# Reordering the attention, group-norm and router steps within each batch iteration on the Scalar, Vector and Tensor engines

A Trainium2 kernel in raw Bass, reviewed for correctness before it was run.

## The reference

~~~python
import numpy as np
import jax
import jax.numpy as jnp
def _softmax(x, axis=-1):
    return jax.nn.softmax(x, axis=axis)
def _gelu(x):
    return jax.nn.gelu(x, approximate=True)
def _silu(x):
    return jax.nn.silu(x)
def _sigmoid(x):
    return jax.nn.sigmoid(x)
def _layernorm(x, axis=-1, eps=1e-05):
    m = jnp.mean(x, axis=axis, keepdims=True)
    v = jnp.var(x, axis=axis, keepdims=True)
    return (x - m) / jnp.sqrt(v + eps)
def _scatter_add(tgt, idx, src, axis=0):
    return tgt.at[idx].add(src)
def _segment_sum(src, seg, n):
    return jax.ops.segment_sum(src, seg, n)
kernel_name = 'mk_early_fusion_d1_tok_img768_r4_2cabc1'
def setup_inputs(seed: int=0):
    np.random.seed(seed)
    _w = jnp.asarray
    def _rec_inputs():
        import jax
        import jax.numpy as jnp
        _rk = jax.random.key(seed)
        x = -0.000222058 + 0.999998 * jax.random.normal(jax.random.fold_in(_rk, 1), (8, 3, 96, 96), jnp.float32)
        txt = 0.00051943 + 0.577438 * jax.random.normal(jax.random.fold_in(_rk, 2), (8, 512, 192), jnp.float32)
        return (x, txt)
    x, txt = _rec_inputs()
    def _L0_tok_setup():
        import jax, jax.numpy as jnp
        import numpy as np
        PATCH = 16
        EMBED = 192
        key = jax.random.key(seed)
        k1, k2, k3 = jax.random.split(key, 3)
        B, C, H, W_ = (32, 3, 128, 128)
        patch_dim = C * PATCH * PATCH
        images = jax.random.normal(k1, (B, C, H, W_), dtype=jnp.float32)
        bound = 1.0 / np.sqrt(patch_dim)
        W = jax.random.uniform(k2, (EMBED, patch_dim), dtype=jnp.float32, minval=-bound, maxval=bound)
        b = jax.random.uniform(k3, (EMBED,), dtype=jnp.float32, minval=-bound, maxval=bound)
        return {'images': images, 'W': W, 'b': b}
    _L0_tok_all = _L0_tok_setup()
    _L0_tok_in = {k: v for k, v in _L0_tok_all.items() if k in ('W', 'b')}
    del _L0_tok_all
    def _L0_attn_setup():
        import jax, jax.numpy as jnp
        import numpy as np
        D_MODEL = 192
        NUM_HEADS = 3
        HEAD_DIM = D_MODEL // NUM_HEADS
        GN_EPS = 1e-05
        def _xavier(key, shape, gain=0.5):
            fan_in, fan_out = (shape[1], shape[0])
            a = gain * np.sqrt(6.0 / (fan_in + fan_out))
            return jax.random.uniform(key, shape, jnp.float32, -a, a)
        key = jax.random.key(seed)
        ks = jax.random.split(key, 5)
        x = jax.random.normal(ks[0], (4, 512, D_MODEL), jnp.float32)
        Wq = _xavier(ks[1], (D_MODEL, D_MODEL))
        Wk = _xavier(ks[2], (D_MODEL, D_MODEL))
        Wv = _xavier(ks[3], (D_MODEL, D_MODEL))
        Wo = _xavier(ks[4], (D_MODEL, D_MODEL))
        gammas = jnp.array([0.9, 0.95, 0.99], jnp.float32)
        gn_weight = jnp.ones((D_MODEL,), jnp.float32)
        gn_bias = jnp.zeros((D_MODEL,), jnp.float32)
        return {'x': x, 'Wq': Wq, 'Wk': Wk, 'Wv': Wv, 'Wo': Wo, 'gammas': gammas, 'gn_weight': gn_weight, 'gn_bias': gn_bias}
    _L0_attn_all = _L0_attn_setup()
    _L0_attn_in = {k: v for k, v in _L0_attn_all.items() if k in ('Wq', 'Wk', 'Wv', 'Wo', 'gammas', 'gn_weight', 'gn_bias')}
    del _L0_attn_all
    def _L0_ffn_setup():
        import jax, jax.numpy as jnp
        import numpy as np
        N_EMBD = 192
        EXPERT_SIZES = [(8, 128), (8, 256)]
        TOP_K = 8
        NORM_TOPK_PROB = True
        EXPERT_WIDTHS = []
        for cnt, w in EXPERT_SIZES:
            EXPERT_WIDTHS += [w] * cnt
        EXPERT_OFFSETS = np.concatenate([[0], np.cumsum(EXPERT_WIDTHS)]).astype(np.int64)
        NUM_EXPERTS = len(EXPERT_WIDTHS)
        TOTAL_WIDTH = int(EXPERT_OFFSETS[-1])
        key = jax.random.key(seed)
        k1, k2, k3, k4 = jax.random.split(key, 4)
        x = jax.random.normal(k1, (1, 512, N_EMBD), dtype=jnp.float32)
        router_w = jax.random.normal(k2, (NUM_EXPERTS, N_EMBD), dtype=jnp.float32) * 0.02
        w1 = jnp.clip(jax.random.normal(k3, (N_EMBD, TOTAL_WIDTH), dtype=jnp.float32) * 0.02, -0.06, 0.06)
        w2 = jnp.clip(jax.random.normal(k4, (TOTAL_WIDTH, N_EMBD), dtype=jnp.float32) * 0.02, -0.06, 0.06)
        return {'x': x, 'router_w': router_w, 'w1': w1, 'w2': w2}
    _L0_ffn_all = _L0_ffn_setup()
    _L0_ffn_in = {k: v for k, v in _L0_ffn_all.items() if k in ('router_w', 'w1', 'w2')}
    del _L0_ffn_all
    return {'x': x, 'txt': txt, 'L0_tok_W': _L0_tok_in['W'], 'L0_tok_b': _L0_tok_in['b'], 'L0_attn_Wq': _L0_attn_in['Wq'], 'L0_attn_Wk': _L0_attn_in['Wk'], 'L0_attn_Wv': _L0_attn_in['Wv'], 'L0_attn_Wo': _L0_attn_in['Wo'], 'L0_attn_gammas': _L0_attn_in['gammas'], 'L0_attn_gn_weight': _L0_attn_in['gn_weight'], 'L0_attn_gn_bias': _L0_attn_in['gn_bias'], 'L0_ffn_router_w': _L0_ffn_in['router_w'], 'L0_ffn_w1': _L0_ffn_in['w1'], 'L0_ffn_w2': _L0_ffn_in['w2']}
def reference(x, txt, L0_tok_W, L0_tok_b, L0_attn_Wq, L0_attn_Wk, L0_attn_Wv, L0_attn_Wo, L0_attn_gammas, L0_attn_gn_weight, L0_attn_gn_bias, L0_ffn_router_w, L0_ffn_w1, L0_ffn_w2):
    import jax
    import jax.numpy as jnp
    def _L0_tok_ref(images, W, b):
        import jax, jax.numpy as jnp
        import numpy as np
        PATCH = 16
        EMBED = 192
        B, C, H, Wd = images.shape
        nh, nw = (H // PATCH, Wd // PATCH)
        p = images.reshape(B, C, nh, PATCH, nw, PATCH)
        p = p.transpose(0, 2, 4, 1, 3, 5).reshape(B, nh * nw, C * PATCH * PATCH)
        return jnp.einsum('bnd,ed->bne', p, W) + b
    def _L0_attn_ref(x, Wq, Wk, Wv, Wo, gammas, gn_weight, gn_bias):
        import jax, jax.numpy as jnp
        import numpy as np
        D_MODEL = 192
        NUM_HEADS = 3
        HEAD_DIM = D_MODEL // NUM_HEADS
        GN_EPS = 1e-05
        def _xavier(key, shape, gain=0.5):
            fan_in, fan_out = (shape[1], shape[0])
            a = gain * np.sqrt(6.0 / (fan_in + fan_out))
            return jax.random.uniform(key, shape, jnp.float32, -a, a)
        B, L, D = x.shape
        H = gammas.shape[0]
        hd = D // H
        q = (x @ Wq.T).reshape(B, L, H, hd)
        k = (x @ Wk.T).reshape(B, L, H, hd)
        v = (x @ Wv.T).reshape(B, L, H, hd)
        scores = jnp.einsum('blhe,bmhe->bhlm', q, k) / jnp.sqrt(jnp.float32(hd))
        pos = jnp.arange(L)
        diff = pos[None, :] - pos[:, None]
        mask = diff >= 0
        dclip = jnp.maximum(diff, 0).astype(jnp.float32)
        decay = jnp.where(mask, gammas[:, None, None] ** dclip, 0.0)
        scores = scores * decay[None]
        weights = jax.nn.softmax(scores, axis=-1)
        o = jnp.einsum('bhlm,bmhe->blhe', weights, v)
        mean = o.mean(axis=(1, 3), keepdims=True)
        var = o.var(axis=(1, 3), keepdims=True)
        o = (o - mean) / jnp.sqrt(var + GN_EPS)
        y = o.reshape(B, L, D) * gn_weight + gn_bias
        return y @ Wo.T
    def _L0_ffn_ref(x, router_w, w1, w2):
        import jax, jax.numpy as jnp
        import numpy as np
        N_EMBD = 192
        EXPERT_SIZES = [(8, 128), (8, 256)]
        TOP_K = 8
        NORM_TOPK_PROB = True
        EXPERT_WIDTHS = []
        for cnt, w in EXPERT_SIZES:
            EXPERT_WIDTHS += [w] * cnt
        EXPERT_OFFSETS = np.concatenate([[0], np.cumsum(EXPERT_WIDTHS)]).astype(np.int64)
        NUM_EXPERTS = len(EXPERT_WIDTHS)
        TOTAL_WIDTH = int(EXPERT_OFFSETS[-1])
        B, S, D = x.shape
        xt = x.reshape(-1, D)
        T = xt.shape[0]
        logits = jnp.einsum('td,ed->te', xt, router_w)
        probs = jax.nn.softmax(logits, axis=-1)
        topk_w, topk_idx = jax.lax.top_k(probs, TOP_K)
        if NORM_TOPK_PROB:
            topk_w = topk_w / jnp.sum(topk_w, axis=-1, keepdims=True)
        comb = jnp.zeros((T, NUM_EXPERTS), dtype=xt.dtype)
        comb = comb.at[jnp.arange(T)[:, None], topk_idx].add(topk_w)
        out = jnp.zeros_like(xt)
        for e in range(NUM_EXPERTS):
            off = int(EXPERT_OFFSETS[e])
            wd = EXPERT_WIDTHS[e]
            h = jax.nn.gelu(xt @ w1[:, off:off + wd])
            out = out + comb[:, e:e + 1] * (h @ w2[off:off + wd, :])
        return out.reshape(B, S, D)
    h = _L0_tok_ref(x, L0_tok_W, L0_tok_b)
    h = jnp.concatenate([h, txt], axis=1)
    h = h + _L0_attn_ref(_layernorm(h, axis=-1), L0_attn_Wq, L0_attn_Wk, L0_attn_Wv, L0_attn_Wo, L0_attn_gammas, L0_attn_gn_weight, L0_attn_gn_bias)
    h = h + _L0_ffn_ref(_layernorm(h, axis=-1), L0_ffn_router_w, L0_ffn_w1, L0_ffn_w2)
    return h
_drawn_inputs = setup_inputs
def setup_inputs(seed=0):
    import zlib
    import numpy as np
    out = dict(_drawn_inputs(seed))
    spreads = {'L0_attn_gn_weight': (1.0, 0.2), 'L0_attn_gn_bias': (0.0, 0.1)}
    factors = {'L0_ffn_router_w': 4.151, 'L0_ffn_w1': 2.967, 'L0_ffn_w2': 2.931}
    for name, (base, spread) in spreads.items():
        noise = np.random.default_rng([zlib.crc32(name.encode()), seed]).standard_normal(out[name].shape)
        drawn = base * np.exp(spread * noise) if base else spread * noise
        out[name] = jnp.asarray(drawn.astype(out[name].dtype))
    for name, factor in factors.items():
        out[name] = (out[name] * factor).astype(out[name].dtype)
    return out
~~~

## The kernel before

This version passed the check below.

Parts that the change does not touch are left out, as marked.

~~~python
from contextlib import ExitStack
import concourse.bass as bass
from concourse import mybir
F32 = mybir.dt.float32
F32R = mybir.dt.float32r
ALU = mybir.AluOpType
ACT = mybir.ActivationFunctionType
AX = mybir.AxisListType
P = 128
B = 8
D = 192
IMG = 36
TXT = 512
L = IMG + TXT
NT = -(-L // P)
LAST = L - (NT - 1) * P
HALF = L // 2
H = 3
HD = D // H
KT = 6
EPS = 1e-5
NEG = -3.0e38
SUMS = 64
KEY_LAST = SUMS + NT - 1
LX = (NT - 1) * P + KEY_LAST
WIDTH = [LX - I * P for I in range(NT)]
OFF = [sum(WIDTH[:I]) for I in range(NT)]
PW = sum(WIDTH)
E = 16
EW = [128] * 8 + [256] * 8
TILE_E = [e for e in range(E) for _ in range(EW[e] // P)]
NW = len(TILE_E)
LAST_OF = [max(k for k in range(NW) if TILE_E[k] == e) for e in range(E)]
TOPK = 8
W1_SHARE = NW * P // B
W2_PART = NW // 4
CREDIT = 1
QK_W, V_W, O_W, R_W = 512, 256, D, E
AW = QK_W + V_W + O_W + R_W
DECAY_L = 127 + L + 1
# ... lines 41 to 44 left out
def early_fusion(nc, patches, txt, tok_w, tok_b, gammas, gn_w, gn_b, attn_w, w1, w2, out):
    ctx = ExitStack()
    phase_a, staging = ExitStack(), ExitStack()
    def sb(name, shape, dt=F32, scope=ctx):
        return scope.enter_context(nc.sbuf_tensor(name, shape, dt))
    def sem(name):
        return ctx.enter_context(nc.semaphore(name))
    with ctx:
        h = sb("h", [P, B, NT, D])
        ident = sb("ident", [P, P])
        ps = ctx.enter_context(nc.psum_tensor("ps", [P, 8, 512], F32))
# ... lines 56 to 124 left out
        decay_rows = nc.dram_tensor("decay_rows", [H, P * DECAY_L], F32).ap()
        x2_dram = nc.dram_tensor("x2_dram", [B, P, 3 * L], F32).ap()
        comb_dram = nc.dram_tensor("comb_dram", [B, E, L], F32).ap()
# ... lines 128 to 137 left out
        v_done, v_copied = sem("v_done"), sem("v_copied")
        s_done, decayed, nm_ready = sem("s_done"), sem("decayed"), sem("nm_ready")
        exp_done, den_ready, probs_ready = sem("exp_done"), sem("den_ready"), sem("probs_ready")
        probs_scaled = sem("probs_scaled")
        pt_done, pt_copied = sem("pt_done"), sem("pt_copied")
        o_done, o_copied = sem("o_done"), sem("o_copied")
        gn_part, gn_sum, gn_var, gn_rstd = sem("gn_part"), sem("gn_sum"), sem("gn_var"), sem("gn_rstd")
        y_coeff, y_hi, y_lo = sem("y_coeff"), sem("y_hi"), sem("y_lo")
        wo_done, wo_added, ln2_var, xn2_ready = sem("wo_done"), sem("wo_added"), sem("ln2_var"), sem("xn2_ready")
        x2t_done, x2_hi, x2_lo, x2_stored = sem("x2t_done"), sem("x2_hi"), sem("x2_lo"), sem("x2_stored")
# ... lines 148 to 169 left out
        def tokens(ap, b, I):
            return ap[:rows(I), bass.ds(b, 1), I, :].rearrange("p a d -> p (a d)")
        @block.sync
        def _(sp):
# ... lines 174 to 262 left out
        def _(pool):
# ... lines 264 to 287 left out
            def halve_w1(b):
# ... lines 289 to 300 left out
                last.then_inc(w1_split, 1)
            rstd_of(0, ln1_var, rstd, mv, veps, nmr, ln1_rstd)
            twice(0, ln1_normed, xn, xn_ready)
            pool.wait_ge(ld_gn, 32)
            def gn_coefficients(t):
                pool.wait_ge(gn_var, nth(t, 1, 1))
                pool.tensor_tensor(grstd[:, :], gvar[:, :], neg_half[:, 0:2], ALU.pow)
                pool.drain()
                pool.tensor_tensor(gscale[:, :], grstd[:, :], gnw[:, :], ALU.mult)
                pool.drain()
                pool.tensor_tensor(gsub[:, :], gtot[:, :, 0], gscale[:, :], ALU.mult)
                pool.drain()
                pool.tensor_tensor(gshift[:, :], gnb[:, :], gsub[:, :], ALU.subtract).then_inc(y_coeff, 1)
            def second_norm(u):
                rstd_of(u, ln2_var, rstdb, mvb, vepsb, nmrb, ln2_rstd)
                twice(u, ln2_normed, xn2, xn2_ready)
            def body(b, tail, router, more):
                if router:
                    second_norm(b - 2)
                if more:
                    rstd_of(b + 1, ln1_var, rstd, mv, veps, nmr, ln1_rstd)
                halve_w1(b)
                if tail:
                    gn_coefficients(b - 1)
                if more:
                    twice(b + 1, ln1_normed, xn, xn_ready)
            iterations(pool, body)
            gn_coefficients(B - 1)
# ... lines 329 to 342 left out
        def _(sc_eng):
            a = sc_eng
            def copy(dst, src):
                return a.activation(dst, src, ACT.Copy)
            a.wait_ge(ld_aw, 16)
            copy(aw_hi[:, :, :], aw_raw[:, :, :]).then_inc(aw_hi_ready, 1)
            a.wait_ge(emb_done, 1)
            a.activation(emb[:, 0, :], ps[:, 0, 0:B * IMG], ACT.Identity, bias=tokb[:, 0:1])
            a.activation(emb[0:HD, 1, :], ps[0:HD, 1, 0:B * IMG], ACT.Identity, bias=tokb[0:HD, 1:2]).then_inc(emb_copied, 1)
            def norm_apply(b, rs, nmean, rs_ready, dst, normed):
                a.wait_ge(rs_ready, nth(b, 1, 1))
                for I in range(NT):
                    r = rows(I)
                    last = a.activation(dst[:r, I, 0:D], tokens(h, b, I), ACT.Identity, bias=nmean[:r, I:I + 1],
                                        scale=rs[:r, I:I + 1])
                last.then_inc(normed, 1)
            def x_hi(b):
# ... lines 360 to 363 left out
            def halves(bank):
                return ps[:, bank:bank + 2, 0:HALF]
            def two(ap):
                return ap.rearrange("p (a n) -> p a n", a=2)
            def scale_probs(b):
                a.wait_ge(den_ready, nth(b, 1, 1))
                for I in range(2):
                    t = pr[0][:, OFF[I]:OFF[I] + WIDTH[I]]
                    last = a.activation(t, t, ACT.Copy, scale=inv_den[0][:, I:I + 1])
                last.then_inc(probs_scaled, 1)
            def qk_round(b, tiles):
                for i, (dst, bank) in enumerate(((q01_hi, 6), (k01_hi, 4), (q2, 0), (k2_hi, 2))):
                    if i not in tiles:
                        continue
                    a.wait_ge(qk_done, nth(b, 4, i + 1))
                    copy(two(dst[:, :]), halves(bank)).then_inc(qk_hi, 1)
            def v_copy(b, parts):
                for i, (bank, t0, n) in enumerate(((5, 0, 2), (4, 2, 2), (3, 4, 1))):
                    if i not in parts:
                        continue
                    r = P if n == 2 else KEY_LAST
                    a.wait_ge(v_done, nth(b, 3, i + 1))
                    src = ps[:r, bank, 0:256 * n].rearrange("p (t d) -> p t d", t=n)
                    copy(v[:r, t0:t0 + n, 0:HD], src[:, :, 0:HD])
                    copy(v[:r, t0:t0 + n, P + HD:3 * P], src[:, :, HD:256]).then_inc(v_copied, 1)
            def exps(b, hh, tiles=range(NT)):
                s = hh % 2
                if hh == 0 and not (isinstance(b, int) and b == 0):
                    a.wait_ge(pt_done, nth(b - 1, 4 * H, 4 * H))
                for I in tiles:
                    if I == 0:
                        a.wait_ge(nm_ready, nth(b, 2 * H, 2 * hh + 1))
                    elif I == 1:
                        a.wait_ge(nm_ready, nth(b, 2 * H, 2 * hh + 2))
                        a.activation(zero_score[s][:, :], nm[s][:, :], ACT.Exp)
                    r = rows(I)
                    cols = slice(OFF[I], OFF[I] + WIDTH[I])
                    last = a.activation(pr[s][:r, cols], sc[s][:r, cols], ACT.Exp, bias=nm[s][:r, I:I + 1],
                                        accum_out=row_sum[s][:r, I:I + 1])
                    if I == NT - 1:
                        last.then_inc(exp_done, 1)
            def pt_copy(b, hh, groups=(0, 1, 2, 3)):
                for g in groups:
                    a.wait_ge(pt_done, nth(b, 4 * H, 4 * hh + g + 1))
                    if g == 0:
                        last = copy(pt[:KEY_LAST, 0, :], ps[:KEY_LAST, 5, :])
                    elif g == 1:
                        copy(pt[:KEY_LAST, 1, 0:LAST], ps[:KEY_LAST, 4, 0:LAST])
                        last = copy(pt[:, 1, 64:64 + 3 * P], ps[:, 4, 64:64 + 3 * P])
                    elif g == 2:
                        last = copy(pt[:, 2, :], ps[:, 5, :])
                    else:
                        last = copy(pt[:, 3, 0:3 * P], ps[:, 4, 0:3 * P])
                    last.then_inc(pt_copied, 1)
            def o_copy(b, i):
                a.wait_ge(o_done, nth(b, 2, i + 1))
                if i == 0 and not (isinstance(b, int) and b == 0):
                    a.wait_ge(y_lo, nth(b - 1, 2, 1))
                tail = 64 * i
                copy(ot[:, i, 0:512], ps[:, 6, :])
                copy(ot[:, i, 512:L], ps[:, 7, tail:tail + LAST]).then_inc(o_copied, 1)
            def y_round(t, parts=(0, 1)):
                if 0 in parts:
                    a.wait_ge(y_coeff, nth(t, 1, 1))
                for i in parts:
                    dst = (y01_hi, y2)[i]
                    a.activation(dst[:, :], ot[:, i, :], ACT.Identity, bias=gshift[:, i:i + 1], scale=gscale[:, i:i + 1])
                    a.activation(ot[:, i, :], ot[:, i, :], ACT.Identity, bias=gshift[:, i:i + 1],
                                 scale=gscale[:, i:i + 1]).then_inc(y_hi, 1)
            def x2_round(t, bank):
                a.wait_ge(x2t_done, nth(t, 3, 1))
                a.wait_ge(x2_stored, CREDIT + 16 * t)
                copy(x2[:, 0, 512:L], ps[:, bank, X2_AT:X2_AT + LAST])
                copy(x2[:, 2, 512:L], ps[:, bank, X2_AT + 64:X2_AT + 64 + LAST]).then_inc(x2_hi, 1)
                a.wait_ge(x2t_done, nth(t, 3, 2))
                copy(x2[:, 0, 0:512], ps[:, 6, :]).then_inc(x2_hi, 1)
                a.wait_ge(x2t_done, nth(t, 3, 3))
                copy(x2[:, 2, 0:512], ps[:, 7, :]).then_inc(x2_hi, 1)
            def logits_copy(t):
                a.wait_ge(lg_done, nth(t, 1, 1))
                copy(lt[:, 0:L].rearrange("p (a n) -> p a n", a=2), ps[0:E, 6:8, 0:HALF]).then_inc(lt_copied, 1)
            def logits_exp(t):
                a.wait_ge(l_sub, nth(t, 1, 1))
                a.activation(lexp[:, :, :], lsub[:, :, :], ACT.Exp).then_inc(l_exp, 1)
            def comb_copy(t, bank):
                a.wait_ge(ct_done, nth(t, 1, 1))
                a.wait_ge(ct_stored, CREDIT + 16 * t)
                copy(ct[:, 0:512], ps[0:E, bank, :])
                copy(ct[:, 512:NT * P], ps[0:E, bank + 1, 0:P]).then_inc(ct_copied, 1)
            def body(b, tail, router, more):
                t, u = b - 1, b - 2
                qk_round(b, (0,))
                if tail:
                    scale_probs(t)
                qk_round(b, (1, 2, 3))
                if tail:
                    pt_copy(t, 2)
                if router:
                    norm_apply(u, rstdb, nmrb, ln2_rstd, xn2, ln2_normed)
                exps(b, 0, (0,))
                if tail:
                    o_copy(t, 1)
                exps(b, 0, (1, 2, 3, 4))
                if router:
                    x2_round(u, 1)
                exps(b, 1, (0,))
                v_copy(b, (0,))
                exps(b, 1, (1,))
                v_copy(b, (1,))
                exps(b, 1, (2,))
                v_copy(b, (2,))
                exps(b, 1, (3, 4))
                if router:
                    logits_copy(u)
                pt_copy(b, 0)
                if router:
                    logits_exp(u)
                if more:
                    norm_apply(b + 1, rstd, nmr, ln1_rstd, xn, ln1_normed)
                pt_copy(b, 1, (0, 1))
                if tail:
                    y_round(t, (0,))
                pt_copy(b, 1, (2, 3))
                if tail:
                    y_round(t, (1,))
                exps(b, 2, (0,))
                o_copy(b, 0)
                if not more:
                    exps(b, 2, (1, 2, 3, 4))
                if router:
                    comb_copy(u, 4 if more else 0)
                if more:
                    x_hi(b + 1)
                if more:
                    exps(b, 2, (1, 2, 3, 4))
            def drain(t, u):
                scale_probs(t)
                pt_copy(t, 2)
                o_copy(t, 1)
                y_round(t)
                norm_apply(u, rstdb, nmrb, ln2_rstd, xn2, ln2_normed)
                x2_round(u, 4)
                norm_apply(t, rstdb, nmrb, ln2_rstd, xn2, ln2_normed)
                logits_copy(u)
                logits_exp(u)
                x2_round(t, 4)
                logits_copy(t)
                comb_copy(u, 0)
                logits_exp(t)
                comb_copy(t, 4)
            for s in (x2_stored, ct_stored, ct_copied):
                a.sem_inc(s, CREDIT)
            norm_apply(0, rstd, nmr, ln1_rstd, xn, ln1_normed)
            x_hi(0)
            iterations(a, body)
            drain(B - 1, B - 2)
            end_of_phase_a(a)
            copy(w2_hi[:, 0:W2_PART, :], w2_first[:, :, 0:P])
            copy(w2_r[:, 0:W2_PART, :], w2_first[:, :, P:256]).then_inc(w2_hi_ready, 1)
            def gelu(b, k):
                a.wait_ge(up_done, nth(b, NW, k + 1))
                if k >= 3 or not isinstance(b, int) or b:
                    a.wait_ge(act_lo_ready, nth(b, NW, k - 2))
                a.activation(act[k % 3][:, :, :], ps[:, 2 * (k % 2):2 * (k % 2) + 2, 0:HALF],
                             ACT.Gelu_apprx_tanh).then_inc(gelu_done, 1)
            def act_round(b, k):
                a.wait_ge(gated, nth(b, NW, k + 1))
                if k >= 3 or not isinstance(b, int) or b:
                    a.wait_ge(down_done, nth(b, NW, k - 2))
                copy(act_hi[k % 3][:, :, :], act[k % 3][:, :, :]).then_inc(act_hi_ready, 1)
# ... lines 534 to 557 left out
        def _(dve):
# ... lines 559 to 573 left out
            dve.memset(mv[:, :, :], 1.0)
            dve.memset(xn[:, NT - 1, :], 0.0)
            dve.wait_ge(aw_hi_ready, 1)
            dve.tensor_tensor(aw_lo[:, :, :], aw_raw[:, :, :], aw_hi[:, :, :], ALU.subtract).then_inc(aw_lo_ready, 1)
# ... lines 578 to 589 left out
            def image_tokens(i):
                return dve.tensor_copy(h[0:IMG, 2 * i:2 * i + 2, 0, :],
                                       ps[0:IMG, 2 + i, 0:2 * D].rearrange("p (b d) -> p b d", b=2))
            dve.wait_ge(ld_h0, 16 * NT)
# ... lines 594 to 604 left out
            for I in range(NT):
                dve.memset(lower_count[:, I:I + 1], float((P - 1) * I))
            def score_padding():
                for t in (0, 1):
                    dve.memset(sc[t][:, :], NEG)
# ... lines 610 to 614 left out
            def sub(dst, src, hi):
                return dve.tensor_tensor(dst, src, hi, ALU.subtract)
            def halves(bank, p0=0):
                return ps[p0:P, bank:bank + 2, 0:HALF]
            def two(ap):
                return ap.rearrange("p (a n) -> p a n", a=2)
            def x_ext(b):
                for i, bank in enumerate((0, 2)):
# ... lines 623 to 633 left out
            def qk_rest(b, tiles):
                for i, (dst, hi, bank) in enumerate(((q01_lo, q01_hi, 6), (k01_lo, k01_hi, 4), (q2, q2, 0), (k2_lo, k2_hi, 2))):
                    if i not in tiles:
                        continue
                    p0 = HD if dst is q2 else 0
                    dve.wait_ge(qk_hi, nth(b, 4, i + 1))
                    sub(two(dst[p0:P, :]), halves(bank, p0), two(hi[p0:P, :])).then_inc(qk_lo, 1)
            def apply_decay(b, hh):
                s = hh % 2
                for I in range(NT):
# ... lines 644 to 652 left out
                    else:
                        src = ps[:r, 3, S_AT[I]:S_AT[I] + n]
                    dve.tensor_tensor_reduce(out=dst, in0=src, in1=tab, scale=1.0 / 8, scalar=0.0 if I else NEG,
                                             op0=ALU.mult, op1=ALU.max,
                                             accum_out=mx[s][:r, I:I + 1]).then_inc(decayed, 1)
                    if I in (0, NT - 1):
                        dve.drain()
                        cols = slice(0, 1) if I == 0 else slice(1, NT)
                        dve.tensor_scalar(nm[s][:, cols], mx[s][:, cols], -1.0, None, ALU.mult).then_inc(nm_ready, 1)
            def normalise(b, hh):
                s = hh % 2
                dve.wait_ge(exp_done, nth(b, H, hh + 1))
# ... lines 665 to 676 left out
            def gn_partial(t):
                dve.wait_ge(o_copied, nth(t, 2, 2))
                for i in range(2):
                    for j in range(2):
                        dve.bn_stats(gst[:, i, 6 * j:6 * j + 6], ot[:, i, j * HALF:(j + 1) * HALF])
                dve.drain()
                for i in range(2):
# ... lines 684 to 697 left out
            def y_rest(t):
                for i, (p0, lo, hi) in enumerate(((0, y01_lo, y01_hi), (HD, y2, y2))):
                    dve.wait_ge(y_hi, nth(t, 2, i + 1))
                    sub(lo[p0:P, :], ot[p0:P, i, :], hi[p0:P, :]).then_inc(y_lo, 1)
            def add_attention(t, banks, parts=(0, 1, 2)):
                for i in parts:
                    bank, t0, n = banks[i], 2 * i, (2, 2, 1)[i]
                    r = P if n == 2 else LAST
# ... lines 706 to 721 left out
            def wide(ap, n):
                return ap.unsqueeze(2).broadcast_to([P, NT, n])
            def router_shift(t):
                dve.wait_ge(lgn_done, nth(t, 1, 1))
# ... lines 726 to 728 left out
                dve.tensor_tensor(lsub[:, :, :], logits, wide(lmax[:, :], E), ALU.subtract).then_inc(l_sub, 1)
            def router_choose(t):
                dve.wait_ge(l_exp, nth(t, 1, 1))
                apart(dve, "dve")
# ... lines 733 to 735 left out
                for I in range(NT):
                    dve.match_replace(left[:, I, :], top[:, I, :], lexp[:, I, :], -1.0)
                dve.tensor_reduce(tsum[:, :], top[:, :, :], AX.X, ALU.add)
                dve.drain()
                dve.reciprocal(tinv[:, :], tsum[:, :])
                dve.tensor_scalar(left[:, :, :], left[:, :, :], 0.0, None, ALU.is_lt)
                dve.drain()
                dve.tensor_tensor(chosen[:, :, :], left[:, :, :], lexp[:, :, :], ALU.mult)
                dve.drain()
                dve.tensor_tensor(comb[:, :, :], chosen[:, :, :], wide(tinv[:, :], E), ALU.mult).then_inc(comb_ready, 1)
            def body(b, tail, router, more):
                t, u = b - 1, b - 2
                if isinstance(b, int) and b == 0:
                    dve.wait_ge(ld_h, 16 * NT)
                qk_rest(b, (0,))
                if router:
                    norm_parts(u, st6b, (0, 1))
                qk_rest(b, (1,))
                if router:
                    norm_parts(u, st6b, (2, 3, 4))
                qk_rest(b, (2, 3))
                if router:
                    dve.drain()
                    norm_join(st6b, mvb, vepsb, ln2_var)
                if isinstance(b, int) and b == 0:
                    dve.wait_ge(ld_decay, 16)
                apply_decay(b, 0)
                if more:
                    norm_stats(b + 1, st6, mv, veps, ln1_var)
                apply_decay(b, 1)
                if router:
                    x2_rest(u, 1)
                normalise(b, 0)
                if tail:
                    gn_partial(t)
                normalise(b, 1)
                if tail:
                    gn_variance(t)
                if router:
                    router_shift(u)
                apply_decay(b, 2)
                if router:
                    router_choose(u)
                if tail:
                    y_rest(t)
                if more:
                    x_ext(b + 1)
                    if tail:
                        add_attention(t, (6, 7, 4), (0,))
                    x_lo(b + 1, (0,))
                    if tail:
                        add_attention(t, (6, 7, 4), (1,))
                    x_lo(b + 1, (1,))
                    if tail:
                        add_attention(t, (6, 7, 4), (2,))
                normalise(b, 2)
                if not more:
                    add_attention(t, (6, 7, 3))
            def drain(t, u):
                gn_partial(t)
                gn_variance(t)
                norm_stats(u, st6b, mvb, vepsb, ln2_var)
                y_rest(t)
                add_attention(t, (0, 1, 3))
                dve.wait_ge(ln2_rstd, nth(u, 1, 1))
                norm_stats(t, st6b, mvb, vepsb, ln2_var)
                x2_rest(u, 4)
                router_shift(u)
                x2_rest(t, 4)
                router_choose(u)
                router_shift(t)
                router_choose(t)
            x_ext(0)
            x_lo(0)
            score_padding()
            iterations(dve, body)
            drain(B - 1, B - 2)
            end_of_phase_a(dve)
            dve.wait_ge(w2_hi_ready, 1)
            sub(w2_lo[:, 0:W2_PART, :], w2_first[:, :, 0:P], w2_hi[:, 0:W2_PART, :])
            sub(w2_r[:, 0:W2_PART, HD:P], w2_first[:, :, P + HD:256], w2_r[:, 0:W2_PART, HD:P]).then_inc(w2_lo_ready, 1)
            def weigh(b, k):
                e = TILE_E[k]
                dve.wait_ge(gelu_done, nth(b, NW, k + 1))
                dve.wait_ge(ld_gate[e % 4], 16 * (b * (E // 4) + e // 4 + 1))
                dve.tensor_tensor(act[k % 3][:, :, :], act[k % 3][:, :, :], gate[e % 4][:, :, :],
                                  ALU.mult).then_inc(gated, 1)
            def act_rest(b, k):
                dve.wait_ge(act_hi_ready, nth(b, NW, k + 1))
                sub(act_lo[k % 3][:, :, :], act[k % 3][:, :, :], act_hi[k % 3][:, :, :]).then_inc(act_lo_ready, 1)
            def ffn(b, more):
                weigh(b, 2)
                for k in range(2, NW - 1):
                    weigh(b, k + 1)
                    act_rest(b, k)
                if more:
                    weigh(b + 1, 0)
                act_rest(b, NW - 1)
                if more:
                    act_rest(b + 1, 0)
                dve.wait_ge(down_done, nth(b, NW, NW))
                dve.tensor_copy(out_r[:, :].rearrange("p (a n) -> p a n", a=2), ps[:, 6:8, 0:HALF]).then_inc(acc_r_copied, 1)
                if more:
                    weigh(b + 1, 1)
                dve.wait_ge(outt_done, nth(b, 1, 1))
# ... lines 841 to 865 left out
        def _(pe):
            def mm(dst, w, x, start, stop):
                return pe.matmul(dst, w, x, start=start, stop=stop)
            def series(dst, pairs):
                for i, (w, x) in enumerate(pairs):
                    last = mm(dst, w, x, i == 0, i == len(pairs) - 1)
                return last
            for k in range(KT):
                if k == 0:
# ... lines 875 to 888 left out
            def weights(c0, c1):
                return aw_hi[:, 0, c0:c1], aw_lo[:, 0, c0:c1], aw_hi[:, 1, c0:c1], aw_lo[:, 1, c0:c1]
            def x_transpose(b):
                pe.wait_ge(xn_ready, nth(b, 1, 1))
                if not isinstance(b, int) or b:
                    pe.wait_ge(decayed, nth(b - 1, NT * H, NT * H))
                for c in range(2):
                    for I in range(NT):
                        r = rows(I)
                        bank, at = (2 * c, I * P) if I < NT - 1 else (2 * c + 1, 0)
                        last = pe.transpose(ps[:, bank, at:at + r], xn[:r, I, c * P:(c + 1) * P], ident[:r, :r])
                    last.then_inc(xt_done, 1)
            def qk(b, tail, router):
# ... lines 902 to 916 left out
            def values(b, tail):
                ah, al, bh, bl = weights(QK_W, QK_W + V_W)
                for I in range(NT):
# ... lines 920 to 924 left out
                    if I == NT - 1:
                        pe.wait_ge(decayed, nth(b, NT * H, 2 * NT))
                    r = P if I < NT - 1 else KEY_LAST
                    c = slice(I * P, I * P + r)
# ... lines 929 to 933 left out
            def scores(b, hh, tail, router):
# ... lines 935 to 940 left out
                for I in range(NT):
                    if hh == 0 and I < 2:
                        pe.wait_ge(qk_lo, nth(b, 4, 3 + I))
                    elif hh and I in (0, 1, 2):
                        k = (hh - 1) * NT + (1, 2, NT)[I]
                        pe.wait_ge(decayed, nth(b, NT * H, k))
                        if hh == 2 and I == 1 and router:
                            pe.wait_ge(l_sub, nth(b - 2, 1, 1))
                        if hh == 2 and I == 1 and tail:
                            pe.wait_ge(gn_var, nth(b - 1, 1, 1))
                        if hh == 2 and I == 2:
                            pe.wait_ge(v_copied, nth(b, 3, 3))
                    r, n = rows(I), L - P * I
                    q = slice(I * P, I * P + r)
                    if I == 0:
                        parts = [(ps[:, 0, 0:HALF], 0, HALF), (ps[:, 1, 0:HALF], HALF, L)]
                    elif I == 1:
                        parts = [(ps[:, 2, 0:n], P, L)]
                    else:
                        parts = [(ps[:r, 3, S_AT[I]:S_AT[I] + n], I * P, L)]
                    for dst, m0, m1 in parts:
                        last = series(dst, [(a_[g, q], b_[g, m0:m1]) for a_, b_ in pairs])
                    if I in (0, 1, 4):
                        last.then_inc(s_done, 1)
            def gn_sums(t, head):
                if head:
                    pe.wait_ge(decayed, nth(t + 1, NT * H, NT + 2))
                pe.wait_ge(gn_part, nth(t, 1, 1))
                mm(ps[:, 2, GN_AT:GN_AT + 4], head_mean[:, :], gmv[:, :, :].rearrange("p i k -> p (i k)"), True, True).then_inc(gn_sum, 1)
            def project(t, last_free, banks):
                ah, al, bh, bl = weights(QK_W + V_W, QK_W + V_W + O_W)
                pe.wait_ge(y_lo, nth(t, 2, 2))
                for I in range(NT):
# ... lines 974 to 978 left out
                    last = series(ps[:r, bank, at:at + D],
                                  [(y01_hi[:, c], ah), (y01_hi[:, c], al), (y01_lo[:, c], ah), (y2[:, c], bh), (y2[:, c], bl)])
                    if I in (1, 3, 4):
                        last.then_inc(wo_done, 1)
            def probs_transpose(b, hh, groups=(0, 1, 2, 3)):
                s = hh % 2
                def tile(dst, I, J):
                    n = P if J < NT - 1 else KEY_LAST
                    r, at = rows(I), OFF[I] + (J - I) * P
                    return pe.transpose(dst, pr[s][:r, at:at + n], ident[:r, :r])
                for g in groups:
                    if g == 0:
# ... lines 991 to 1042 left out
            def logits_transpose(u, head):
                pe.wait_ge(lt_copied, nth(u, 1, 1))
                if head:
                    pe.wait_ge(decayed, nth(u + 2, NT * H, NT + 2))
                apart(pe, "pe")
                for I in range(NT):
                    at = LG_AT + I * E
                    last = pe.transpose(ps[:, 2, at:at + E], lt[:, I * P:(I + 1) * P], ident[0:E, 0:E])
                last.then_inc(lgn_done, 1)
            def comb_transpose(u, first):
                pe.wait_ge(comb_ready, nth(u, 1, 1))
                for I in range(NT):
                    bank, at = (first, I * P) if I < NT - 1 else (first + 1, 0)
                    last = pe.transpose(ps[0:E, bank, at:at + P], comb[:, I, :], ident[:, :])
                last.then_inc(ct_done, 1)
            def body(b, tail, router, more):
                t, u = b - 1, b - 2
                qk(b, tail, router)
                if tail:
                    pe.wait_ge(qk_lo, nth(b, 4, 2))
                    probs_transpose(t, 2, (0, 1))
                scores(b, 0, tail, router)
                if tail:
                    probs_transpose(t, 2, (2, 3))
                    pe.wait_ge(qk_lo, nth(b, 4, 1))
                    attend(t, 2)
                scores(b, 1, tail, router)
                if router:
                    pe.wait_ge(o_copied, nth(t, 2, 2))
                    pe.wait_ge(decayed, nth(b, NT * H, NT + 1))
                    x2_transpose(u, 1)
                values(b, tail)
                if router:
                    logits(u)
                pe.wait_ge(v_copied, nth(b, 3, 3))
                probs_transpose(b, 0, (0, 1))
                if router:
                    logits_transpose(u, True)
                if tail:
                    gn_sums(t, True)
                probs_transpose(b, 0, (2, 3))
                if tail and not router:
                    pe.wait_ge(o_copied, nth(t, 2, 2))
                attend(b, 0)
                pe.wait_ge(pt_copied, nth(b, 4 * H, 4))
                probs_transpose(b, 1, (0, 1))
                scores(b, 2, tail, router)
                probs_transpose(b, 1, (2, 3))
                attend(b, 1)
                if more:
                    x_transpose(b + 1)
                if router:
                    comb_transpose(u, 4 if more else 0)
                if tail and more:
                    pe.wait_ge(o_copied, nth(b, 2, 1))
                    project(t, (ct_copied, CREDIT + nth(u, 1, 1)) if router else None, (6, 7, 4))
            def drain(t, u):
                pe.wait_ge(o_copied, nth(t, 2, 1))
                project(u, None, (6, 7, 3))
                probs_transpose(t, 2)
                pe.wait_ge(wo_added, nth(u, 3, 3))
                attend(t, 2)
                gn_sums(t, False)
                pe.wait_ge(ct_copied, CREDIT + nth(u - 1, 1, 1))
                project(t, None, (0, 1, 3))
                pe.wait_ge(o_copied, nth(t, 2, 2))
                x2_transpose(u, 4)
                logits(u)
                pe.wait_ge(gn_var, nth(t, 1, 1))
                logits_transpose(u, False)
                x2_transpose(t, 4)
                logits(t)
                pe.wait_ge(wo_added, nth(t, 3, 3))
                comb_transpose(u, 0)
                pe.wait_ge(l_sub, nth(u, 1, 1))
                logits_transpose(t, False)
                comb_transpose(t, 4)
            x_transpose(0)
            iterations(pe, body)
            drain(B - 1, B - 2)
            end_of_phase_a(pe)
            pe.wait_ge(w1_split, B)
            def up(b, k, parts=(0, 1)):
                if k == 0 and 0 in parts:
                    pe.wait_ge(ld_x2, 16 * (b + 1))
                if k >= 2 or not isinstance(b, int) or b:
                    pe.wait_ge(gelu_done, nth(b, NW, k - 1))
                w = slice(k * P, (k + 1) * P)
                for n in parts:
                    def x(c):
                        return x2_all[:, bass.ds(b, 1), c, n * HALF:(n + 1) * HALF].rearrange("p a n -> p (a n)")
                    last = series(ps[:, 2 * (k % 2) + n, 0:HALF],
                                  [(w1_hi[:, 0, w], x(0)), (w1_lo[:, 0, w], x(0)), (w1_hi[:, 0, w], x(1)),
                                   (w1_hi[:, 1, w], x(2)), (w1_lo[:, 1, w], x(2))])
                if 1 in parts:
                    last.then_inc(up_done, 1)
            def down(b, k):
# ... lines 1140 to 1145 left out
                hi, lo = act_hi[k % 3], act_lo[k % 3]
                if k == 0 and (not isinstance(b, int) or b):
                    pe.wait_ge(out_ready, nth(b - 1, 2, 1))
                for n in range(2):
                    mm(ps[:, 4 + n, 0:HALF], w2_hi[:, k, :], hi[:, n, :], first, False)
                    mm(ps[:, 4 + n, 0:HALF], w2_lo[:, k, :], hi[:, n, :], False, False)
                    mm(ps[:, 4 + n, 0:HALF], w2_hi[:, k, :], lo[:, n, :], False, last_k)
                if k == 0 and (not isinstance(b, int) or b):
                    pe.wait_ge(out_ready, nth(b - 1, 2, 2))
                for n in range(2):
# ... lines 1156 to 1184 left out
LG_AT = L - P
GN_AT = LG_AT + NT * E
X2_AT = 320
S_AT = {2: 0, 3: L - 2 * P, 4: (L - 2 * P) + (L - 3 * P)}
def _stack(np, wt):
    return np.ascontiguousarray(np.stack([wt[0:128], np.concatenate([wt[128:192], wt[128:192]])], axis=1))
def kernel(x, txt, L0_tok_W, L0_tok_b, L0_attn_Wq, L0_attn_Wk, L0_attn_Wv, L0_attn_Wo, L0_attn_gammas,
           L0_attn_gn_weight, L0_attn_gn_bias, L0_ffn_router_w, L0_ffn_w1, L0_ffn_w2):
# ... lines 1193 to 1201 left out
    def columns(vec):
        return np.stack([vec[0:128], np.concatenate([vec[128:192], vec[128:192]])], axis=1)
    arrays = {
        "patches": img.transpose(1, 0, 2),
# ... lines 1206 to 1217 left out
    args = [nc.dram_tensor(n, a.shape, F32, kind="ExternalInput").ap() for n, a in arrays.items()]
    out = nc.dram_tensor("out", (B, L, D), F32, kind="ExternalOutput").ap()
    early_fusion(nc, *args, out)
    r = run_bass_kernel_spmd(nc, [arrays], core_ids=[0])
    return r.results[0]["out"]
~~~

## The change

The change shortens stalls in the software-pipelined phase A loop. Head 0's probability transposes start once the first two value copies are out, and `normalise(b, 0)` runs ahead of `x2_rest`. The group-norm output is split into `y_round` and `y_whole`, so each half fills a gap while the Scalar engine would wait for transposes. The router's choice moves ahead of head 2's decay, score padding fills the wait for the first transpose, and PE waits are restated where the order no longer implies them.

~~~diff
--- before.py
+++ after.py
@@ -421,16 +421,16 @@
                     a.wait_ge(y_lo, nth(b - 1, 2, 1))
                 tail = 64 * i
                 copy(ot[:, i, 0:512], ps[:, 6, :])
                 copy(ot[:, i, 512:L], ps[:, 7, tail:tail + LAST]).then_inc(o_copied, 1)
-            def y_round(t, parts=(0, 1)):
-                if 0 in parts:
+            def y_of(dst, i):
+                return a.activation(dst, ot[:, i, :], ACT.Identity, bias=gshift[:, i:i + 1], scale=gscale[:, i:i + 1])
+            def y_round(t, i):
+                if i == 0:
                     a.wait_ge(y_coeff, nth(t, 1, 1))
-                for i in parts:
-                    dst = (y01_hi, y2)[i]
-                    a.activation(dst[:, :], ot[:, i, :], ACT.Identity, bias=gshift[:, i:i + 1], scale=gscale[:, i:i + 1])
-                    a.activation(ot[:, i, :], ot[:, i, :], ACT.Identity, bias=gshift[:, i:i + 1],
-                                 scale=gscale[:, i:i + 1]).then_inc(y_hi, 1)
+                y_of((y01_hi, y2)[i][:, :], i)
+            def y_whole(t, i):
+                y_of(ot[:, i, :], i).then_inc(y_hi, 1)
             def x2_round(t, bank):
                 a.wait_ge(x2t_done, nth(t, 3, 1))
                 a.wait_ge(x2_stored, CREDIT + 16 * t)
                 copy(x2[:, 0, 512:L], ps[:, bank, X2_AT:X2_AT + LAST])
@@ -471,22 +471,26 @@
                 exps(b, 1, (1,))
                 v_copy(b, (1,))
                 exps(b, 1, (2,))
                 v_copy(b, (2,))
+                pt_copy(b, 0, (0, 1))
                 exps(b, 1, (3, 4))
                 if router:
                     logits_copy(u)
-                pt_copy(b, 0)
+                pt_copy(b, 0, (2, 3))
+                if more:
+                    norm_apply(b + 1, rstd, nmr, ln1_rstd, xn, ln1_normed)
                 if router:
                     logits_exp(u)
-                if more:
-                    norm_apply(b + 1, rstd, nmr, ln1_rstd, xn, ln1_normed)
+                if tail:
+                    y_round(t, 0)
                 pt_copy(b, 1, (0, 1))
                 if tail:
-                    y_round(t, (0,))
+                    y_whole(t, 0)
+                    y_round(t, 1)
                 pt_copy(b, 1, (2, 3))
                 if tail:
-                    y_round(t, (1,))
+                    y_whole(t, 1)
                 exps(b, 2, (0,))
                 o_copy(b, 0)
                 if not more:
                     exps(b, 2, (1, 2, 3, 4))
@@ -499,9 +503,11 @@
             def drain(t, u):
                 scale_probs(t)
                 pt_copy(t, 2)
                 o_copy(t, 1)
-                y_round(t)
+                for i in range(2):
+                    y_round(t, i)
+                    y_whole(t, i)
                 norm_apply(u, rstdb, nmrb, ln2_rstd, xn2, ln2_normed)
                 x2_round(u, 4)
                 norm_apply(t, rstdb, nmrb, ln2_rstd, xn2, ln2_normed)
                 logits_copy(u)
@@ -762,21 +768,20 @@
                 apply_decay(b, 0)
                 if more:
                     norm_stats(b + 1, st6, mv, veps, ln1_var)
                 apply_decay(b, 1)
+                normalise(b, 0)
                 if router:
                     x2_rest(u, 1)
-                normalise(b, 0)
                 if tail:
                     gn_partial(t)
                 normalise(b, 1)
                 if tail:
                     gn_variance(t)
                 if router:
                     router_shift(u)
+                    router_choose(u)
                 apply_decay(b, 2)
-                if router:
-                    router_choose(u)
                 if tail:
                     y_rest(t)
                 if more:
                     x_ext(b + 1)
@@ -804,11 +809,11 @@
                 x2_rest(t, 4)
                 router_choose(u)
                 router_shift(t)
                 router_choose(t)
+            score_padding()
             x_ext(0)
             x_lo(0)
-            score_padding()
             iterations(dve, body)
             drain(B - 1, B - 2)
             end_of_phase_a(dve)
             dve.wait_ge(w2_hi_ready, 1)
@@ -1071,17 +1076,18 @@
                     pe.wait_ge(o_copied, nth(t, 2, 2))
                     pe.wait_ge(decayed, nth(b, NT * H, NT + 1))
                     x2_transpose(u, 1)
                 values(b, tail)
+                pe.wait_ge(v_copied, nth(b, 3, 2))
+                probs_transpose(b, 0, (0, 1))
                 if router:
                     logits(u)
-                pe.wait_ge(v_copied, nth(b, 3, 3))
-                probs_transpose(b, 0, (0, 1))
+                probs_transpose(b, 0, (2, 3))
                 if router:
                     logits_transpose(u, True)
                 if tail:
                     gn_sums(t, True)
-                probs_transpose(b, 0, (2, 3))
+                pe.wait_ge(v_copied, nth(b, 3, 3))
                 if tail and not router:
                     pe.wait_ge(o_copied, nth(t, 2, 2))
                 attend(b, 0)
                 pe.wait_ge(pt_copied, nth(b, 4 * H, 4))
@@ -1090,8 +1096,10 @@
                 probs_transpose(b, 1, (2, 3))
                 attend(b, 1)
                 if more:
                     x_transpose(b + 1)
+                if not more:
+                    pe.wait_ge(decayed, nth(b, NT * H, NT * H))
                 if router:
                     comb_transpose(u, 4 if more else 0)
                 if tail and more:
                     pe.wait_ge(o_copied, nth(b, 2, 1))
~~~

## The check

The check is the build for the chip, then a run in the instruction-level simulator with its race detector on. The run must end, and the outputs must be finite and agree with the reference within bounds. The ways it can end:

A. it passes
B. a data race: two accesses to the same memory (SBUF, PSUM or DRAM) that nothing orders, a PSUM bank conflict among them
C. a semaphore race: a wait that different increments can meet, or an increment or clear that is not ordered with a wait and can change what the wait sees
D. deadlock or hang: instructions wait on each other for ever, whether the build finds the cycle, the simulator stops, or the run times out
E. NaN or inf turns up in an output or on the way
F. wrong values: finite, but they differ from the reference by more than the check allows
G. a read of memory that was never written or still holds another tile's data, or an access out of bounds
H. the build refuses the kernel: no space, an operand or instruction that the hardware rules do not allow, or a check of the builder such as low-precision accumulation
I. the chip stops the program with an error

## The review, before the run

The elided helpers are taken to hold the waits that the passing version needs.

**Value banks.** `values(b)` fills banks 5, 4 and 3, which `v_copy` empties in that order.
- The weaker wait `v_copied, nth(b, 3, 2)` covers banks 5 and 4, the only ones `probs_transpose(b, 0, (0, 1))` writes.
- Bank 3 and the rest of `v` matter to `attend(b, 0)`, now behind `v_copied` 3, and to `scores(b, 2)` at I == 2, which keeps its own wait.

**Head 0 transposes.** Scalar issues `pt_copy(b, 0, (0, 1))` after `v_copy(b, (2,))`.
- It needs PE groups 0 and 1, which need `normalise(b, 0)`, hence `exp_done` for head 0. That is already posted.
- Groups 2 and 3 reuse banks 5 and 4 after those copies.
- PE runs `logits(u)` before groups 2 and 3. Scalar runs `logits_copy(u)` before `pt_copy(b, 0, (2, 3))`. No cycle.

**Banks 1, 6 and 7.** `x2_rest(u, 1)` reads them later than before. `logits(u)` needs its results and still precedes `scores(b, 2)`, which rewrites bank 1. `attend(b, 0)` rewrites 6 and 7 after `logits_transpose` waits `lt_copied`.

**Bank 2.** `logits_transpose` and `gn_sums` both wait `decayed` NT + 2. DVE waits `gn_sum` before it reads either result. `scores(b, 2)` at I == 1 still waits `l_sub` and `gn_var`.

**Earlier `router_choose`.** DVE now waits `l_exp(u)` before `apply_decay(b, 2)`.
- Scalar reaches `logits_exp` after head 0's copies and `norm_apply(b + 1)`. The latter needs Pool's `rstd_of(b + 1)`, fed by `norm_stats` earlier in the body. None of these needs head 2's decay.
- `comb` is rewritten after `lgn_done(u)`, which PE posts after `comb_transpose(u - 1)`.
- `comb_ready` no longer implies that head 2's scores were read. With `more`, `x_transpose(b + 1)` waits all 15 decays. In the last body `comb_transpose(u, 0)` writes banks 0 and 1, and the new `decayed, nth(b, NT * H, NT * H)` closes that: 7·15 + 15 = 120. It also protects bank 3 for the drain's `project`.

**Group-norm output.** `y_round(t, 0)` waits `y_coeff(t)` before head 1's copies. The chain is `gn_partial`, `gn_sums`, `gn_variance`, then Pool's `gn_coefficients`, and no link needs `pt_copy(b, 1)`.
- `y01_hi` and `y2` were last read by `project(t - 1)`. PE posts head 0's `pt_done` for b after it, and Scalar has waited for that.
- `y_whole` stands after `y_round` in Scalar's order, and it reads the same `ot` view that it overwrites.
- `y_hi` still rises twice per batch, after both writes of a half, and the drain keeps the old order.
- `o_copy(b, 0)` still waits `y_lo` before it refills `ot[:, 0, :]`.

**Shared SBUF.** `pr[0]` is rewritten by `exps(b, 2)` after all four head 0 `pt_done` counts. `sc[0]`, `nm[0]` and `row_sum[0]` are reused after DVE waited head 0's `exp_done`. `xn` is rewritten after its PE transpose.

**Vector adjacency.** The new neighbours (`normalise` to `x2_rest`, `x2_rest` to `gn_partial`, `router_choose` to `apply_decay`) share no written operand, so no drain is lost between them. `router_shift` followed by `router_choose` already occurs in the drain.

**Least trusted place.** `score_padding()` no longer follows `x_ext(0)`, so it loses the order from the first transpose. This would matter only if `sc` overlaid staging memory still in use. DVE has already subtracted `aw_raw` and copied the image tokens out of PSUM, which puts the embedding's reads behind it. A hidden Pool temporary under `sc` is the remaining risk.

Shapes, dtypes and arithmetic are unchanged. Only order moves.

Chances: A 86, B 6, C 1, D 3, E 1, F 1, G 1, H 1, I 0.

Forecast: A

## The result

The version passed the check.

## An earlier try

An earlier version of this change failed with a data race:

~~~text
PsumBankConflict: PSUM bank conflict (core 0): DVE READ(ps) and the earlier PE WRITE(ps) both use PSUM bank 2, partitions 0-31, and nothing orders them: the earlier instruction is PE instruction #578 and engine DVE is only synchronized with PE instructions through #577. Two engines may not access one 2048-byte PSUM bank within the same 32-partition quadrant at the same time, reads included and whether or not their bytes overlap (here partitions 0-127 on PE and 0-127 on DVE): the bank is one single-ported RAM per partition and the hardware does not arbitrate. On trn2 the NEFF runs to completion and NRT reports TRAINIUM_NC_ERROR_TYPE_PSUM_COLLISION (NRT_EXEC_COMPLETED_WITH_ERR, code 1004), a colliding read can return corrupted data and a colliding Activation or DVE write is mostly dropped; measured for every pairing of a PE write, an Activation read or write and a DVE read or write in one block, clean across quadrants and across banks. Order the two with a semaphore wait, or put them on different banks. (neuron-cc's scheduler fences such pairs, in a pass concourse does not run; Tile serializes the accesses to each PSUM bank.)
[cut]
~~~

From that version to this one:

~~~diff
--- before.py
+++ after.py
@@ -471,22 +471,22 @@
                 exps(b, 1, (1,))
                 v_copy(b, (1,))
                 exps(b, 1, (2,))
                 v_copy(b, (2,))
                 pt_copy(b, 0, (0, 1))
                 exps(b, 1, (3, 4))
                 if router:
                     logits_copy(u)
                 pt_copy(b, 0, (2, 3))
+                if more:
+                    norm_apply(b + 1, rstd, nmr, ln1_rstd, xn, ln1_normed)
                 if router:
                     logits_exp(u)
-                if more:
-                    norm_apply(b + 1, rstd, nmr, ln1_rstd, xn, ln1_normed)
                 if tail:
                     y_round(t, 0)
                 pt_copy(b, 1, (0, 1))
                 if tail:
                     y_whole(t, 0)
                     y_round(t, 1)
                 pt_copy(b, 1, (2, 3))
                 if tail:
                     y_whole(t, 1)
@@ -768,24 +768,23 @@
                 apply_decay(b, 0)
                 if more:
                     norm_stats(b + 1, st6, mv, veps, ln1_var)
                 apply_decay(b, 1)
                 normalise(b, 0)
                 if router:
                     x2_rest(u, 1)
                 if tail:
                     gn_partial(t)
-                if router:
-                    router_shift(u)
                 normalise(b, 1)
                 if tail:
                     gn_variance(t)
                 if router:
+                    router_shift(u)
                     router_choose(u)
                 apply_decay(b, 2)
                 if tail:
                     y_rest(t)
                 if more:
                     x_ext(b + 1)
                     if tail:
                         add_attention(t, (6, 7, 4), (0,))
                     x_lo(b + 1, (0,))
@@ -1092,18 +1091,20 @@
                     pe.wait_ge(o_copied, nth(t, 2, 2))
                 attend(b, 0)
                 pe.wait_ge(pt_copied, nth(b, 4 * H, 4))
                 probs_transpose(b, 1, (0, 1))
                 scores(b, 2, tail, router)
                 probs_transpose(b, 1, (2, 3))
                 attend(b, 1)
                 if more:
                     x_transpose(b + 1)
+                if not more:
+                    pe.wait_ge(decayed, nth(b, NT * H, NT * H))
                 if router:
                     comb_transpose(u, 4 if more else 0)
                 if tail and more:
                     pe.wait_ge(o_copied, nth(b, 2, 1))
                     project(t, (ct_copied, CREDIT + nth(u, 1, 1)) if router else None, (6, 7, 4))
             def drain(t, u):
                 pe.wait_ge(o_copied, nth(t, 2, 1))
                 project(u, None, (6, 7, 3))
                 probs_transpose(t, 2)
~~~

## Which parts matter

Each of these was run through the same check:

- the change without its part at lines 808 to 1078 (from `x_ext(0)`) of the kernel before: deadlocked ("DeadlockException: Deadlock detected! / simulate(): machine quiescent with 30 timeline(s) still parked — deadlock: /   core 0 I-1873: parked on SemWait { wait: SyncWait { sync_type: semaphore, id: 132, ant_name: Some("s_done"), wait_mode: sem_ge_imm, wait_value: Some(7), wait_reg: None }, receive_overhead_ns: 11 }")
- the change without its part at lines 1083 to 1094 (from `probs_transpose(b, 0, (2, 3))`) of the kernel before: failed with a data race ("PsumBankConflict: PSUM bank conflict (core 0): Activation READ(ps) and the earlier PE WRITE(ps) both use PSUM bank 5, partitions 0-31, and nothing orders them: the earlier instruction is PE instruction #158 and engine Activation is only synchronized with PE instructions through #151. Two engines may not access one 2048-byte PSUM bank within the same 32-partition quadrant at the same time, reads included and whether or not their bytes overlap (here partitions 0-127 on PE and 0-127 on Activation): the bank is one single-ported RAM per partition and the har")

## Why

**Bank 2, the place that decided the earlier try.** `logits_transpose(u, True)` and `gn_sums(t, True)` both write bank 2, and DVE reads both results.
- On PE, `logits_transpose` posts `lgn_done` and `gn_sums` follows. In this version DVE runs `gn_variance(t)` first, then `router_shift(u)`.
- `gn_variance` consumes the result behind `gn_sum` (its wait is in lines left out). PE posts `gn_sum` after both writes.
- The earlier try ran `router_shift(u)` before `normalise(b, 1)` and `gn_variance(t)`. DVE then knew only `lgn_done` when it read the logits, and the next PE write could land in the same bank. The report fits: DVE synchronised "through #577", conflict with "#578", bank 2.
- The next writer, `scores(b, 2)` at I == 1, waits `l_sub` and `gn_var`, so it follows both reads.

That try differs from the final version in three places. The message speaks only for bank 2.

**Head 0's transposes.** `v_copy` empties banks 5, 4, 3 in that order, so `pe.wait_ge(v_copied, nth(b, 3, 2))` frees the banks of groups 0 and 1. `pe.wait_ge(v_copied, nth(b, 3, 3))` still stands before `attend(b, 0)`. A wait of 1 would not cover bank 4, so group 1 could write it while `v_copy` still reads it (not run).

**The two runs with a part left out.** By line numbers, each unbalances `probs_transpose(b, 0, (2, 3))`: one part adds the new call, the other removes the old one.
- Without lines 808 to 1078 the call vanishes. In Scalar's order, `pt_copy(b, 0, (2, 3))` comes before `pt_copy(b, 1, ...)` and waits for a third `pt_done`. In PE's order, `pe.wait_ge(pt_copied, nth(b, 4 * H, 4))` stands before the next call that could post one, and before `scores(b, 2)`. PE waits for Scalar's third and fourth copies, and Scalar waits for PE. The parked `s_done` wait of 7 agrees: `scores` posts three per head, so 7 is head 2's first on trip 0.
- Without lines 1083 to 1094 the call runs twice. Group 2 is four tiles into bank 5 and group 3 is three into bank 4. From #151, the end of the first group 2, 151 + 3 + 4 = 158 is the end of the second. The gap leaves no room for `logits_transpose` or `gn_sums`, so it fits a trip with neither.

So both runs show that the PE edits belong together. Neither isolates `v_copied` 2 against 3, the `score_padding()` move or the added `decayed` wait.

**Router choice before head 2's decay.** `comb_ready` used to imply that `apply_decay(b, 2)` had read its scores, and now it does not.
- With `more`, `x_transpose(b + 1)` waits for all 15 decays before `comb_transpose`.
- In the last body `comb_transpose(u, 0)` writes banks 0 and 1, which hold head 2's first score tile. The added `pe.wait_ge(decayed, nth(b, NT * H, NT * H))` asks for 7·15 + 15 = 120. By reading, leaving out this wait alone would expose that bank reuse (not run).
- DVE waits `l_exp` here. Scalar's `logits_exp(u)` stands before `exps(b, 2, (0,))`, so it needs nothing from head 2. Placed after it, the two would wait on each other (not run).

**Split group-norm output.** In Scalar's order `y_round` reads `ot` before `y_whole`, and `y_whole` itself reads the same view that it overwrites. `y_hi` still rises twice per batch, each time after both writes of its half. Posting it from `y_round` would let DVE subtract from an unscaled `ot` (not run).

Not settled: whether `norm_apply` had to move ahead of `logits_exp`. The old order passed in the kernel before, with other steps around it, and no wait printed here makes the move necessary for correctness; the old order was not run alone in this version.

## On a chip

The pass says nothing about whether the new order saves time, and no timing is shown. On silicon, the VectorE page of the Trainium skill reports stale same-engine reads between adjacent Vector instructions without a semaphore; that the new neighbours on DVE share no such operand rests on the code, part of which is left out.

## The review in hindsight

The forecast was right. The step that decided it was "DVE waits `gn_sum` before it reads either result", together with the `l_sub` and `gn_var` waits for the next writer. The earlier try failed exactly when that stopped being true for the logits.

The review also saw why `comb_ready` lost a meaning and that the added `decayed` wait restores it, with the count 120. It separated `v_copied` 2 from 3 by bank order.

One real flaw is where it put its distrust. It named `score_padding()` as the least trusted place, and gave bank 2 three short sentences. It did not spell out that `router_shift`, whose printed wait is `lgn_done`, gets the order behind `gn_sum` from its place after `gn_variance`, although `lgn_done` alone, followed on PE by `gn_sums` into the same bank, shows how thin that order is.

## What to carry to other kernels

When steps are reordered, ask for each PSUM bank whether the reader's wait covers the last write to the bank or only the write of the data it wants. A second producer on another engine that follows in the same bank and 32-partition quadrant, with nothing ordering it against the read, can collide even at other columns, as the earlier try and the PSUM page of the Trainium skill show. When a call is moved on one engine, remove the old one and add the new one together: run without the part that held one half, this change deadlocked or raced.
